# A change to a kernel

A Trainium2 kernel in Tile. Each change is traced through the code before it is run; then its result is given, and at the end why.

## The inputs

The reference program's inputs, by name, type and shape:

~~~text
x: float32 [4, 256, 256]
fside_BxSxS_0: float32 [4, 256, 256]
cond_512: float32 [4, 64]
L0_cond_w: float32 [256]
L0_cond_u: float32 [256]
L0_attn_w_qkv: float32 [256, 8192]
L0_attn_w_z: float32 [256, 4096]
L0_attn_w_b: float32 [256, 32]
L0_attn_w_a: float32 [256, 32]
L0_attn_conv_w: float32 [8192, 4]
L0_attn_dt_bias: float32 [32]
L0_attn_a_log: float32 [32]
L0_attn_norm_w: float32 [128]
L0_attn_w_out: float32 [4096, 256]
L0_cond2_w: float32 [256]
L0_cond2_u: float32 [256]
L0_ffn_gate_w: float32 [64, 256]
L0_ffn_gate_bias: float32 [64]
L0_ffn_w1: float32 [64, 64, 256]
L0_ffn_w2: float32 [64, 256, 64]
L0_ffn_shared_up: float32 [256, 256]
L0_ffn_shared_down: float32 [256, 256]
L1_cond_w: float32 [256]
L1_cond_u: float32 [256]
L1_attn_W_in: float32 [1024, 256]
L1_attn_conv_w: float32 [512, 512]
L1_attn_W_x: float32 [160, 512]
L1_attn_W_dt: float32 [512, 128]
L1_attn_b_dt: float32 [512]
L1_attn_D: float32 [512]
L1_attn_W_out: float32 [256, 512]
L1_cond2_w: float32 [256]
L1_cond2_u: float32 [256]
L1_ffn_w_router: float32 [256, 8]
L1_ffn_w_fc: float32 [8, 256, 256]
L1_ffn_w_proj: float32 [8, 256, 256]
~~~

## The kernel

This version passes the check below. Parts that the changes do not touch are left out, as marked.

~~~python
from contextlib import ExitStack
import numpy as np
import concourse.bass as bass
import concourse.tile as tile
from concourse import mybir
from concourse._compat import with_exitstack
F32 = mybir.dt.float32
F32R = mybir.dt.float32r
BF16 = mybir.dt.bfloat16
AF = mybir.ActivationFunctionType
ALU = mybir.AluOpType
AX = mybir.AxisListType
PSUM = bass.MemoryType.PSUM
DRAM = bass.MemoryType.DRAM
P = 128
B, T, C = 4, 256, 256
NTOK = B * T
NH = 16
BIG = 3.0e38
IDENT, LT, SL, MASK = range(4)
# ... lines 21 to 31 stand in the diff
    c = np.arange(P)[None, :]
    m = np.zeros((P, 4, P), np.float32)
    m[:, IDENT] = r == c
    m[:, LT] = r <= c
    m[:, SL] = r > c
    m[:, MASK] = np.where(r > c, -1.0e30, 0.0)
    return m
def _indicators():
# ... lines 40 to 47 left out
def _rows(a, n=P):
    k = a.shape[0] // n
    return np.ascontiguousarray(a.reshape(k, n, *a.shape[1:]).swapaxes(0, 1))
def _all(a):
    return np.ascontiguousarray(np.broadcast_to(a[None], (P, *a.shape)))
def _lay_out(i):
    d = {}
    d["consts"] = _constants()
    d["indic"] = _indicators()
    d["lower8"] = _lower8()
    d["xT"] = _rows(i["x"].reshape(NTOK, C).T)
    d["fT"] = _rows(i["fside_BxSxS_0"].reshape(NTOK, C).T)
    d["cond"] = _all(i["cond_512"])
    wu = [i[f"{n}_{v}"] for n in ("L0_cond", "L0_cond2", "L1_cond", "L1_cond2") for v in "wu"]
    d["wu"] = np.ascontiguousarray(np.stack(wu).reshape(4, 2, 2, P).transpose(3, 0, 1, 2))
    qkv = _rows(i["L0_attn_w_qkv"])
    kq = [qkv[:, :, at : at + 2048].reshape(P, 2, NH, P) for at in (2048, 0)]
    d["wkq"] = np.ascontiguousarray(np.concatenate(kq, 3).transpose(2, 0, 1, 3))
    wv = qkv[:, :, 4096:].reshape(P, 2, NH, 256)
    d["wv"] = np.ascontiguousarray(wv.transpose(2, 0, 1, 3))
    wz = _rows(i["L0_attn_w_z"]).reshape(P, 2, NH, 256)
    d["wz"] = np.ascontiguousarray(wz.transpose(2, 0, 1, 3))
    wo = i["L0_attn_w_out"].reshape(NH, 2, P, C)
    d["wo"] = np.ascontiguousarray(wo.transpose(0, 2, 1, 3))
    d["wba"] = np.concatenate([_rows(i["L0_attn_w_b"]), _rows(i["L0_attn_w_a"])], 2)
    d["convw"] = _rows(i["L0_attn_conv_w"])
    d["dta"] = _all(np.stack([i["L0_attn_dt_bias"], i["L0_attn_a_log"]]))
# ... lines 75 to 93 left out
def _over(ap, axis, n):
    ap = ap.unsqueeze(axis)
    shape = list(ap.shape)
    shape[axis] = n
    return ap.to_broadcast(shape)
class Unit:
    def __init__(self, group, h, s, at, w):
        self.group, self.h, self.s, self.w = group, h, s, w
        self.tag = f"{h}_{s}"
        self.cols = slice(s * 512, s * 512 + 512)
        self.at = slice(at * 8, at * 8 + 8)
class Group:
    def __init__(self, g):
        self.tag = f"g{g}"
        self.units = []
        for h in range(g * GROUP, g * GROUP + GROUP):
            w = {}
            for s in range(HALVES):
                self.units.append(Unit(self, h, s, len(self.units), w))
class Program:
    def __init__(self, ctx, tc, t):
        self.ctx, self.tc, self.nc, self.t = ctx, tc, tc.nc, t
        nc = self.nc
        keep = self.keep = ctx.enter_context(tc.tile_pool(name="keep", bufs=1))
        def load(name, engine=None):
            src = t[name]
            to = keep.tile(list(src.shape), F32, name=f"sb_{name}", tag=name)
            (engine or nc.sync).dma_start(out=to, in_=src)
            return to
        self.cond = load("cond", nc.scalar)
# ... lines 124 to 131 stand in the diff
        ]
        self.neghalf = keep.tile([P, 4], F32, name="neghalf", tag="neghalf")
        nc.vector.memset(self.neghalf, -0.5)
        self.dram = ctx.enter_context(tc.tile_pool(name="dram", bufs=1, space=DRAM))
        self.rpool = ctx.enter_context(tc.tile_pool(name="rpool", bufs=2))
        self.scr = ctx.enter_context(tc.tile_pool(name="scr", bufs=1))
        self.ratios = [
            self.dram.tile([P, 2, NTOK], F32, name=f"ratio{c}", tag=f"ratio{c}") for c in range(4)
        ]
        self.cond_scalars()
    def split(self, x, hi, lo, first, second):
        if first is self.nc.scalar:
            first.copy(hi, x)
        else:
            first.tensor_scalar(hi, x, 1.0, 0.0, ALU.mult, ALU.add)
        second.tensor_tensor(lo, x, hi.bitcast(F32), ALU.subtract)
    def product(self, ps, pairs, start=True, stop=True):
        n = len(pairs)
        for k, ((ah, al), (bh, bl)) in enumerate(pairs):
            mm = self.nc.tensor.matmul
            mm(ps, ah, bh, start=start and k == 0, stop=False)
            mm(ps, ah, bl, start=False, stop=False)
            mm(ps, al, bh, start=False, stop=stop and k == n - 1)
    def const(self, at):
        return self.ident if at == IDENT else self.consts[:, at, :]
    def cond_scalars(self):
        nc, keep = self.nc, self.keep
        tf = keep.tile([P, B], F32, name="tf", tag="tf")
        nc.vector.tensor_reduce(tf, self.cond, AX.X, ALU.add)
        nc.scalar.activation(tf, tf, AF.Sigmoid)
        tfd = keep.tile([P, B], F32, name="tfd", tag="tfd")
        nc.vector.tensor_scalar(tfd, tf, 0.5, 0.5, ALU.mult, ALU.add)
        self.tfo = keep.tile([P, B], F32, name="tfo", tag="tfo")
        nc.vector.tensor_scalar(self.tfo, tf, 0.2, 0.8, ALU.mult, ALU.add)
        ew = keep.tile([P, 4, 2], F32, name="ew", tag="ew")
        nc.scalar.activation(ew, self.wu[:, :, 0, :], AF.Exp)
        nc.scalar.activation(ew, ew, AF.Exp, scale=-1.0)
        self.decay = keep.tile([P, 4, 2, B], F32, name="decay", tag="decay")
        nc.vector.tensor_tensor(
            self.decay, _over(ew, 3, B), tfd[:, None, None, :].to_broadcast([P, 4, 2, B]), ALU.mult
        )
    def ratio_piece(self, c, cc, b, to=None):
        nc = self.nc
        cols = slice(b * T, b * T + T)
        def new(n):
            return self.scr.tile([P, T], F32, name=f"{n}_{c}_{cc}_{b}", tag=n)
        f = self.rpool.tile([P, T], F32, name=f"f_{c}_{cc}_{b}", tag="f")
        nc.sync.dma_start(out=f, in_=self.t["fT"][:, cc, cols])
        ek, euk = new("ek"), new("euk")
        nc.vector.tensor_scalar_min(ek, f, 30.0)
        nc.scalar.activation(ek, ek, AF.Exp)
        nc.vector.tensor_scalar(euk, f, self.wu[:, c, 1, cc : cc + 1], 30.0, ALU.add, ALU.min)
        nc.scalar.activation(euk, euk, AF.Exp)
        nc.gpsimd.tensor_tensor(euk, euk, ek, ALU.subtract)
        decay = self.decay[:, c, cc, b : b + 1].to_broadcast([P, T])
        def both_ways(src, extra, n):
            fw, bw = new(f"fw{n}"), new("bw")
            nc.vector.tensor_tensor_scan(fw, decay, src, 0.0, ALU.mult, ALU.add)
            nc.vector.tensor_tensor_scan(
                bw[:, ::-1], decay, src[:, ::-1], 0.0, ALU.mult, ALU.add
            )
            nc.gpsimd.tensor_tensor(fw, fw, bw, ALU.add)
# ... lines 194 to 210 left out
    def first_act(self, pool):
# ... lines 212 to 214 left out
        for _, cc, b in self.ratio_pieces(0):
            at = slice(b * T, b * T + T)
            to = self.actT[:, cc, at]
            self.ratio_piece(0, cc, b, to)
            self.split(to, *(a[:, cc, at] for a in self.act), nc.scalar, nc.vector)
    def conditioned(self, c, pool):
        nc = self.nc
        self.actT = pool.tile([P, 2, NTOK], F32, name=f"actT{c}", tag="actT")
        for half in range(2):
            cols = slice(half * 512, half * 512 + 512)
            for cc in range(2):
                ratio = pool.tile([P, 512], F32, name=f"rat{c}_{half}{cc}", tag=f"rat{half}{cc}")
                nc.sync.dma_start(out=ratio, in_=self.ratios[c][:, cc, cols])
                to = self.actT[:, cc, cols]
                nc.scalar.activation(to, self.xT[:, cc, cols], AF.Sigmoid)
                nc.vector.tensor_tensor(to, to, ratio, ALU.mult)
                hi, lo = (a[:, cc, cols] for a in self.act)
                self.split(to, hi, lo, nc.scalar, nc.vector)
    def gates(self, mm, pool):
        nc, keep, scr = self.nc, self.keep, self.scr
        shape = [P, 2, 2, 32, 2]
        def flat(x):
# ... lines 237 to 239 left out
        self.eG = keep.tile(shape, F32, name="eG", tag="eG")
        self.decE = keep.tile(shape, F32, name="decE", tag="decE")
        ps = mm.tile([P, 512], F32, name="gates_ps", tag="mm")
        psv = ps.rearrange("p (t w h) -> p t w h", w=2, h=32)
        for t in range(8):
            for k in range(2):
                nc.tensor.matmul(
                    ps[:, t * 64 : t * 64 + 64],
                    self.actT[:, k, t * P : t * P + P],
                    self.wba[:, k, :],
# ... lines 250 to 253 left out
        dt = self.dta[:, 0, :]
        for t in range(8):
            s, b, n = t // 4, t // 2 % 2, t % 2
            nc.scalar.activation(self.nbeta[:, s, n, :, b], psv[:, t, 0, :], AF.Sigmoid)
            nc.vector.tensor_tensor(y[:, s, n, :, b], psv[:, t, 1, :], dt, ALU.add)
        nc.vector.tensor_scalar_mul(flat(self.nbeta), flat(self.nbeta), -1.0)
        y = flat(y)
# ... lines 261 to 264 left out
        nc.scalar.activation(e, e, AF.Exp)
# ... lines 266 to 268 left out
        nc.vector.tensor_tensor(d, d, z, ALU.add)
# ... lines 270 to 272 left out
        nc.vector.tensor_tensor(w, w, z, ALU.add)
        nc.vector.tensor_tensor(w, w, e, ALU.mult)
        nc.vector.scalar_tensor_tensor(w, y, 0.0, w, ALU.max, ALU.add)
        na = pool.tile([P, 32], F32, name="na", tag="na")
        nc.scalar.activation(na, self.dta[:, 1, :], AF.Exp)
# ... lines 278 to 284 left out
        ps = mm.tile([P, 512], F32, name="rows_ps", tag="mm")
        for s in range(2):
            cols = slice(s * P, s * P + P)
            nc.tensor.matmul(ps[:, cols], y[:, cols], self.const(LT), start=True, stop=True)
        left = scr.tile([P, 2, P], F32, name="Gleft", tag="bw")
        nc.scalar.copy(left, ps[:, :256].rearrange("p (s t) -> p s t", s=2))
        self.G = self.dram.tile([2, P, 3, P], BF16, name="G", tag="G")
        for k in range(3):
            part = pool.tile([P, 2, P], BF16, name=f"G{k}", tag=f"G{k}")
# ... lines 294 to 296 left out
            nc.sync.dma_start(out=self.G[:, :, k, :].rearrange("s r t -> r s t"), in_=part)
        ps = mm.tile([P, 512], F32, name="decay_ps", tag="mm")
        nc.tensor.matmul(ps[:, :256], self.const(LT), y, start=True, stop=True)
        nc.tensor.matmul(ps[:, 256:], self.const(SL), y, start=True, stop=True)
        nc.scalar.activation(flat(self.eG), ps[:, :256], AF.Exp)
        nc.scalar.activation(flat(self.decE), ps[:, 256:], AF.Exp)
    def decay_operands(self, pool):
        nc, keep = self.nc, self.keep
        self.identb = keep.tile([P, P], BF16, name="identb", tag="identb")
# ... lines 306 to 329 stand in the diff
            self.decay_operands(pool)
            self.gates(mm, pool)
        with ExitStack() as es:
            self.psum = es.enter_context(tc.tile_pool(name="psum", bufs=1, space=PSUM))
# ... lines 334 to 361 stand in the diff
        return self.psum.tile(list(shape), F32, name=f"{use}_{u.tag}", tag=use, bufs=BANKS[use])
    def weights(self, u, *names):
        nc = self.nc
        if u.s:
            return
        for name in names:
            raw = self.tile(u, [P, 2, 256], "raw", bufs=2)
            nc.sync.dma_start(out=raw, in_=self.t[name][u.h])
            bufs = 2 if name in TWICE else 1
            u.w[name] = [
                self.tile(u, [P, 2, 256], name + n, bufs=bufs, dtype=F32R) for n in ("hi", "lo")
            ]
            self.split(raw, *u.w[name], nc.gpsimd, nc.gpsimd)
    def convolved(self, u, use, wT, at, ci):
        nc = self.nc
        ps = self.bank(u, use)
        self.linear(ps, wT, at, self.act, u.cols)
        psv = ps.rearrange("p (b t) -> p b t", b=2)
        acc = self.tile(u, [P, 2, T], "acc", ACC)
        nc.scalar.activation(acc, psv, AF.Copy, scale=self.convw[:, ci, 3:4])
        for d in (1, 2, 3):
            nc.vector.scalar_tensor_tensor(
                acc[:, :, d:],
                psv[:, :, : T - d],
                self.convw[:, ci, 3 - d : 4 - d],
                acc[:, :, d:],
                ALU.mult,
                ALU.add,
            )
        return acc
# ... lines 392 to 397 stand in the diff
        heads = slice(2 * h, 2 * h + 2)
        def new(*args, **kw):
# ... lines 400 to 430 stand in the diff
        nc.vector.tensor_scalar(q2, ss[:, :, :, 1], 1e-6 * P, 1e-12 * P, ALU.mult, ALU.add)
        u.qeps = new([P, 2, 2, 2], "qeps", PENDING + 1)
# ... lines 433 to 470 stand in the diff
        for n in range(2):
            ps = self.bank(u, "prepare")
            for b in range(2):
                nc.tensor.matmul(
                    ps[:, b * 256 : b * 256 + 256],
                    kq[n][:, b, 0, :],
                    kq[n][:, b].rearrange("p j d -> p (j d)"),
                    start=True,
# ... lines 479 to 488 stand in the diff
            nc.sync.dma_start(out=u.group.Rd[at, u.at, :], in_=u.R[at, :, at])
        yield
    def urgent(self, steps):
        while True:
            with self.tc.high_priority(URGENT):
                if next(steps, self) is self:
                    return
            yield
    def invert(self, g):
        nc = self.nc
        def new(name, shape=(P, 32, 32), bufs=1, tag=None):
            name, tag = f"{name}_{g.tag}", tag or name
            return self.ap.tile(list(shape), F32, name=name, tag=tag, bufs=bufs)
        R = new("Rt")
# ... lines 503 to 509 stand in the diff
            size = shape[1] * shape[2]
            tmp = new("tmp", (P, 256))[:, :size].rearrange("p (i c) -> p i c", c=m + 1)
            below = Y[:, m + 1 :, : m + 1]
            nc.vector.tensor_tensor(
                tmp,
                R[:, m + 1 :, m : m + 1].to_broadcast(shape),
                Y[:, m : m + 1, : m + 1].to_broadcast(shape),
                ALU.mult,
            )
# ... lines 519 to 525 stand in the diff
                at = slice(32 * q, 32 * q + 32)
# ... lines 527 to 532 stand in the diff
        def new(*args, **kw):
# ... lines 534 to 540 stand in the diff
            at = slice(32 * q, 32 * q + 32)
            nc.sync.dma_start(out=T64[at, :, at], in_=T32[at])
        def small(lo, size):
            return lv().rearrange("p a d -> p (a d)")[lo : lo + size, : 8 * size].rearrange(
                "p (a d) -> p a d", a=8
            )
# ... lines 547 to 560 stand in the diff
            ps = small(a.start, 32)
            blocks(ps, U[b], X32[b])
            nc.scalar.copy(X[a, :, b], ps)
        b = quarter[1]
        ps = small(32, 32)
# ... lines 566 to 591 stand in the diff
        nc.scalar.copy(X[a, :, b], ps)
        yield
# ... lines 594 to 607 stand in the diff
                nc.tensor.matmul(ps[:, p, :], lhsT(p), rhs[:, p, :], start=True, stop=True)
            return ps
        def vob(x):
            return x.rearrange("p v b d -> p (v b) d")
        def vb(x):
            return x.rearrange("p (v b) d -> p v b d", v=2)
        def norm(n):
            rs = new([P, 4], "rs", 2)
            on = vob(o[:, n])
            for p in range(4):
                self.square(u, on[:, p, :], rs[:, p : p + 1])
            qeps = u.qeps[:, n].rearrange("p v b -> p (v b)")
            nc.vector.scalar_tensor_tensor(rs, rs, 1.0 / P, qeps, ALU.mult, ALU.add)
            nc.gpsimd.tensor_tensor(rs, rs, self.neghalf, ALU.pow)
            nc.gpsimd.tensor_tensor(on, on, _over(rs, 2, P), ALU.mult)
        ps = problems(lambda p: X[:, p, :], vob(vo[0]))
        vn = new([P, 4, P], "vn", VN)
        nc.scalar.copy(vn, ps)
        V0 = new([P, 2, 2, P], "rest", RE)
        nc.vector.tensor_tensor(
# ... lines 628 to 651 stand in the diff
        yield
        def with_state(j):
            ps = lv()
            flat = ps.rearrange("p q d -> p (q d)")
# ... lines 656 to 662 stand in the diff
                )
            return ps.rearrange("p (b v) d -> p v b d", b=2)
        ps = with_state(0)
        rest = new([P, 4, P], "rest", RE)
        for v in range(2):
            for b in range(2):
# ... lines 669 to 675 stand in the diff
                )
# ... lines 677 to 719 stand in the diff
            for k in range(rhs[0].shape[1])
        ]
        self.product(ps, pairs, start, stop)
    def ranks(self, pool, x, lower8):
        nc = self.nc
        gt = pool.tile([P, 8, 8, 8], F32, name="rk_gt", tag="rk_gt")
        eq = pool.tile([P, 8, 8, 8], F32, name="rk_eq", tag="rk_eq")
        rank = pool.tile([P, 8, 8], F32, name="rk", tag="rk")
        other, own = _over(x, 2, 8), _over(x, 3, 8)
        nc.vector.tensor_tensor(gt, other, own, ALU.is_gt)
        nc.vector.tensor_tensor(eq, other, own, ALU.is_equal)
        nc.vector.tensor_tensor(eq, eq, _over(lower8, 1, 8), ALU.mult)
        nc.vector.tensor_tensor(gt, gt, eq, ALU.add)
        nc.vector.tensor_reduce(rank, gt, AX.X, ALU.add)
        return rank
    def logits(self, pool, w, n):
        ps = pool.tile([P, 512], F32, name="logits", tag="tr")
# ... lines 737 to 746 left out
    def by_expert(self, psp, pool, w, n):
        nc = self.nc
        wT = pool.tile([n, NTOK], F32, name="wT", tag="wT")
        for half in range(2):
            ps = psp.tile([P, 512], F32, name=f"wT_ps{half}", tag="tr")
            for t in range(4):
                nc.tensor.transpose(
                    ps[:n, t * P : t * P + P], w[:, half * 4 + t, :], self.const(IDENT)
                )
            nc.scalar.copy(wT[:, half * 512 : half * 512 + 512], ps[:n, :])
        return wT
    def add_to_x(self, acc):
        for (cc, half), ps in acc.items():
            to = self.xT[:, cc, half * 512 : half * 512 + 512]
            self.nc.vector.tensor_tensor(to, to, ps, ALU.add)
    def weighted_square(self, pool, ps, wb, name):
# ... lines 763 to 769 left out
        parts = [pool.tile([P, 512], F32R, name=f"hw{n}_{name}", tag=f"hw{n}") for n in ("hi", "lo")]
        self.split(hw, *parts, nc.scalar, nc.gpsimd)
        return parts
    def parts(self, pool, x, name, first, second, **kw):
        shape = list(x.shape)
        hl = [pool.tile(shape, F32R, name=f"{name}{n}", tag=f"{kw.get('tag', name)}{n}") for n in ("hi", "lo")]
        self.split(x, *hl, first, second)
        return hl
    def down(self, acc, hw, w, **kw):
        for cc in range(2):
            at = slice(cc * P, cc * P + P)
            self.product(acc[cc], [([x[:, at] for x in w], hw)], **kw)
    def rows_out(self, wT, n, name):
        rows = self.nc.dram_tensor(name, (n, NTOK), F32, kind="Internal").ap()
        self.nc.sync.dma_start(out=rows, in_=wT)
        return rows
    def experts64(self, between):
        nc, tc, t = self.nc, self.tc, self.t
        with ExitStack() as es:
            fp = es.enter_context(tc.tile_pool(name="fp", bufs=1))
            self.conditioned(1, fp)
            wp = es.enter_context(tc.tile_pool(name="fw", bufs=3))
            hp = es.enter_context(tc.tile_pool(name="fh", bufs=4))
            accp = es.enter_context(tc.tile_pool(name="facc", bufs=1, space=PSUM))
            psp = es.enter_context(tc.tile_pool(name="fps", bufs=2, space=PSUM))
            def load(name):
                to = fp.tile(list(t[name].shape), F32, name=f"sb_{name}", tag=name)
                nc.sync.dma_start(out=to, in_=t[name])
                return to
# ... lines 799 to 801 left out
            def new(name, shape=(P, 8, 64)):
                return fp.tile(list(shape), F32, name=name, tag=name)
# ... lines 804 to 837 left out
            rows = self.rows_out(self.by_expert(psp, fp, sb, 64), 64, "rows64")
            acc = {
# ... lines 840 to 844 left out
            for m in range(2):
                for half, cols in enumerate(halves):
# ... lines 847 to 849 left out
                    to = [acc[cc, half] for cc in range(2)]
                    self.down(to, hw, [x[:, m, :] for x in sdnT], start=m == 0, stop=False)
            for q in range(8):
                w12 = wp.tile([P, 4, 2, C], F32, name=f"w12_{q}", tag="w12")
                nc.sync.dma_start(out=w12, in_=t["w12"][q])
                for j in range(4):
                    pair = 4 * q + j
# ... lines 857 to 864 left out
                    for half, cols in enumerate(halves):
# ... lines 866 to 869 left out
                        to = [acc[cc, half] for cc in range(2)]
# ... lines 871 to 874 left out
    def gated_mix(self):
        nc, tc, t = self.nc, self.tc, self.t
        with ExitStack() as es:
            wp = es.enter_context(tc.tile_pool(name="gm", bufs=1))
            self.conditioned(2, wp)
            psp = es.enter_context(tc.tile_pool(name="gmps", bufs=4, space=PSUM))
            def load(name):
                to = wp.tile(list(t[name].shape), F32, name=f"sb_{name}", tag=name)
                nc.sync.dma_start(out=to, in_=t[name])
                return to
# ... lines 885 to 888 left out
            xi = [wp.tile([P, 4, NTOK], F32R, name=f"xi{n}", tag=f"xi{n}") for n in ("hi", "lo")]
            y = [wp.tile([P, 4, 512], F32R, name=f"y{n}", tag=f"y{n}") for n in ("hi", "lo")]
            zs = wp.tile([P, 4, NTOK], F32, name="zsl1", tag="zsl1")
# ... lines 892 to 894 left out
                    ps = psp.tile([P, 512], F32, name=f"in{m}{half}", tag="ps")
# ... lines 896 to 900 left out
            for half, cols in enumerate(halves):
                for m in range(4):
                    ps = psp.tile([P, 512], F32, name=f"mix{m}{half}", tag="ps")
# ... lines 904 to 909 left out
                for cc in range(2):
                    ps = psp.tile([P, 512], F32, name=f"out{cc}{half}", tag="ps")
                    self.linear(ps, woutT, cc, y, slice(0, 512))
                    self.add_to_x({(cc, half): ps})
    def experts8(self):
        nc, tc, t = self.nc, self.tc, self.t
        with ExitStack() as es:
            fp = es.enter_context(tc.tile_pool(name="ep", bufs=1))
            self.conditioned(3, fp)
            wp = es.enter_context(tc.tile_pool(name="ew", bufs=3))
            hp = es.enter_context(tc.tile_pool(name="eh", bufs=4))
            accp = es.enter_context(tc.tile_pool(name="eacc", bufs=1, space=PSUM))
            psp = es.enter_context(tc.tile_pool(name="eps", bufs=2, space=PSUM))
# ... lines 923 to 932 left out
            nc.vector.tensor_tensor(lg, lg, _over(m8, 2, 8), ALU.subtract)
            nc.scalar.activation(lg, lg, AF.Exp)
            nc.vector.tensor_tensor(lg, lg, rank, ALU.mult)
            nc.vector.tensor_reduce(m8, lg, AX.X, ALU.add)
            nc.vector.reciprocal(m8, m8)
            nc.vector.tensor_tensor(lg, lg, _over(m8, 2, 8), ALU.mult)
            rows = self.rows_out(self.by_expert(psp, fp, lg, 8), 8, "rows8")
            acc = {
                (cc, half): accp.tile([P, 512], F32, name=f"eacc{cc}{half}", tag=f"acc{cc}{half}")
                for cc in range(2)
                for half in range(2)
            }
            for e in range(8):
                w = wp.tile([P, 2, 2, C], F32, name=f"fcpj{e}", tag="fcpj")
                nc.sync.dma_start(out=w, in_=t["fcpj"][e])
                we = self.parts(wp, w, f"fcpj{e}", nc.gpsimd, nc.vector, tag="we")
                wb = hp.tile([P, NTOK], F32, name=f"ewb{e}", tag="wb")
                nc.sync.dma_start(out=wb, in_=rows[e : e + 1, :].to_broadcast([P, NTOK]))
                for half in range(2):
                    cols = slice(half * 512, half * 512 + 512)
                    for m in range(2):
                        name = f"e{e}{half}{m}"
                        ps = psp.tile([P, 512], F32, name=f"h{name}", tag="h")
                        self.linear(ps, [x[:, 0] for x in we], m, self.act, cols)
                        hw = self.weighted_square(hp, ps, wb[:, cols], name)
                        self.down(
                            [acc[cc, half] for cc in range(2)],
# ... lines 960 to 963 left out
                        )
            self.add_to_x(acc)
    def spread(self, c, at, step):
        out = {}
        for n, piece in enumerate(self.ratio_pieces(c)):
            out.setdefault(at + n * step, []).append(lambda p=piece: self.ratio_piece(*p))
        return out
# ... lines 971 to 978 stand in the diff
def kernel(**inputs):
    import concourse.bacc as bacc
    from concourse.bass_utils import run_bass_kernel_spmd
    arrays = _lay_out({k: np.asarray(v) for k, v in inputs.items()})
    nc = bacc.Bacc("TRN2", target_bir_lowering=False, num_devices=1)
    t = {
        k: nc.dram_tensor(f"in_{k}", a.shape, mybir.dt.from_np(a.dtype), kind="ExternalInput").ap()
        for k, a in arrays.items()
# ... lines 987 to 990 left out
    r = run_bass_kernel_spmd(nc, [{f"in_{k}": a for k, a in arrays.items()}], core_ids=[0])
    got = np.asarray(r.results[0]["out_x"])
    return np.ascontiguousarray(got.transpose(1, 0, 2).reshape(C, NTOK).T).reshape(B, T, C)
~~~

## The check

Each version is built for the chip and then run in the instruction-level simulator with its race detector on. The run must end, and the outputs must be finite and agree with the reference within bounds. A version can fail by a data race, a semaphore race, a deadlock, NaN or inf, wrong values, a read of memory that it has not written, or a refusal by the build. The simulator fills memory that was never written with NaN and refuses most reads of bytes that still belong to an earlier tile. Tile gives a tile its slot at its first write; tiles of one tag take their slots in the order in which the code first writes them, while other ready work may be reordered; a deadlock over slots is found when the kernel is built.

## Change 1, to the kernel above

~~~diff
--- before.py
+++ after.py
@@ -21,11 +21,13 @@
 GROUP, HALVES = 2, 2
 UNITS = GROUP * HALVES
 PENDING = 8
-VO, ACC, VN, TWICE = 1, 2, 1, ("wkq",)
-OO, RE, ST, ZS = 1, 1, 1, 1
-BANKS = {"prepare": 2, "complete": 3, "finish": 3}
-AHEAD = 5
-EARLY = 1
+VO, ACC, VN, TWICE = 2, 2, 1, ("wkq",)
+OO, RE, ST, ZS = 2, 1, 1, 1
+BANKS = {"keys": 1, "prepare": 2, "values": 1, "complete": 1, "finish": 2, "output": 1}
+AHEAD = 7
+KEPT, BACK, KQ = 3, 2, 2
+KEPT_SHAPES = {"attn0": (P, 4, P), "attn1": (P, 4, P), "kq": (P, 2, 2, P), "k_tok": (P, 2, P)}
+EARLY = 2
 URGENT = None
 def _constants():
     r = np.arange(P)[:, None]
@@ -124,8 +126,6 @@
         self.wu = load("wu", nc.scalar)
         self.xT = load("xT", nc.scalar)
         self.convw = load("convw")
-        self.wba = load("wba", nc.scalar)
-        self.dta = load("dta", nc.scalar)
         self.normw = load("normw", nc.scalar)
         self.act = [
             keep.tile([P, 2, NTOK], F32R, name=f"act{n}", tag=f"act{n}") for n in ("hi", "lo")
@@ -306,24 +306,30 @@
         self.maskb = keep.tile([P, P], BF16, name="maskb", tag="maskb")
         nc.vector.tensor_copy(self.identb, self.const(IDENT))
         nc.vector.tensor_copy(self.maskb, self.const(MASK))
-        self.gl = [keep.tile([P, P], BF16, name=f"gl{n}", tag=f"gl{n}") for n in range(2)]
-        self.gr = [keep.tile([P, 512], BF16, name=f"gr{n}", tag=f"gr{n}") for n in range(2)]
+        self.gl = [keep.tile([P, P], BF16, name=f"gl{n}", tag=f"gl{n}") for n in range(4)]
+        self.gr = [keep.tile([P, 512], BF16, name=f"gr{n}", tag=f"gr{n}") for n in range(4)]
         self.T64 = [keep.tile([P, 8, 64], F32, name=f"T64_{n}", tag=f"T64_{n}") for n in range(2)]
         indic = pool.tile([32, 512], F32, name="indic", tag="indic")
         nc.sync.dma_start(out=indic, in_=self.t["indic"])
-        for n in range(2):
+        self.ones = keep.tile([P, 1], F32, name="ones", tag="ones")
+        nc.gpsimd.memset(self.ones, 1.0)
+        for n in range(4):
             nc.gpsimd.memset(self.gl[n], 0.0)
             nc.gpsimd.memset(self.gl[n][:3, :], 1.0)
             nc.gpsimd.memset(self.gr[n], 0.0)
             nc.scalar.copy(self.gr[n][:32, :], indic)
+        for n in range(2):
             nc.gpsimd.memset(self.T64[n][:64], 0.0)
     def attention(self, between):
         nc, tc = self.nc, self.tc
         with tc.tile_pool(name="mm0", bufs=2, space=PSUM) as mm, tc.tile_pool(
             name="first", bufs=1
         ) as pool:
-            self.consts = pool.tile([P, 4, P], F32, name="consts", tag="consts")
-            nc.sync.dma_start(out=self.consts, in_=self.t["consts"])
+            def load(name):
+                to = pool.tile(list(self.t[name].shape), F32, name=name, tag=name)
+                nc.sync.dma_start(out=to, in_=self.t[name])
+                return to
+            self.consts, self.wba, self.dta = load("consts"), load("wba"), load("dta")
             self.ident = self.keep.tile([P, P], F32, name="ident", tag="ident")
             nc.gpsimd.tensor_copy(self.ident, self.consts[:, IDENT, :])
             self.first_act(pool)
@@ -334,28 +340,51 @@
             self.ap = es.enter_context(tc.tile_pool(name="ap", bufs=1))
             groups = [Group(g) for g in range(NH // GROUP)]
             units = [u for g in groups for u in g.units]
+            self.kept = [
+                [
+                    {
+                        name: self.dram.tile(list(shape), F32, name=f"{name}_{h}_{x}", tag=f"{name}_{h}_{x}")
+                        for name, shape in KEPT_SHAPES.items()
+                    }
+                    for h in range(NH)
+                ]
+                for x in range(HALVES)
+            ]
             def together(*streams):
                 streams = list(streams)
                 while streams:
                     streams = [x for x in streams if next(x, self) is not self]
-            for u in units[:UNITS]:
-                together(self.prepare(u))
-            more = (x for u in units[UNITS:AHEAD] for x in self.prepare(u))
-            together(self.urgent(self.invert(groups[0])), more)
-            for n in range(len(units) + 1):
+            def prepared(n):
+                if units[n].s == 0:
+                    yield from self.urgent(self.decays(units[n : n + HALVES]))
+                yield from self.prepare(units[n])
+            together(self.keys(units[0]))
+            for n in range(UNITS):
+                together(prepared(n), self.keys(units[n + 1]))
+            more = (x for n in range(UNITS, AHEAD) for x in prepared(n))
+            keys = (x for n in range(UNITS, AHEAD) for x in self.keys(units[n + 1]))
+            together(self.urgent(self.invert(groups[0])), more, keys)
+            for n in range(len(units) + 2):
                 streams = []
-                if n:
+                if n > 1:
+                    streams.append(self.output(units[n - 2]))
+                if 0 < n <= len(units):
                     streams.append(self.finish(units[n - 1]))
                 if n < len(units):
                     streams.append(self.complete(units[n]))
+                    streams.append(self.values(units[n]))
                 g, last = divmod(n + EARLY, UNITS)
                 if last == 0 and 0 < g < len(groups):
                     streams.append(self.urgent(self.invert(groups[g])))
                 if n + AHEAD < len(units):
-                    streams.append(self.prepare(units[n + AHEAD]))
+                    streams.append(prepared(n + AHEAD))
+                if n + AHEAD + 1 < len(units):
+                    streams.append(self.keys(units[n + AHEAD + 1]))
                 together(*streams)
-                for f in between.get(n, ()):
-                    f()
+                if between.get(n):
+                    with tc.issue_after(self.latest):
+                        for f in between[n]:
+                            f()
     def tile(self, u, shape, name, bufs=1, dtype=F32):
         return self.ap.tile(shape, dtype, name=f"{name}_{u.tag}", tag=name, bufs=bufs)
     def bank(self, u, use, shape=(P, 512)):
@@ -392,6 +421,36 @@
     def square(self, u, x, total):
         sq = self.tile(u, [P, P], "sq")
         self.nc.scalar.activation(sq, x, AF.Square, accum_out=total)
+    def decays(self, units):
+        nc = self.nc
+        for u in units:
+            u.decays = []
+            for n in range(2):
+                at = 2 * u.s + n
+                gl, gr = self.gl[at], self.gr[at]
+                rows = self.G[u.s, n * 64 + 4 * u.h : n * 64 + 4 * u.h + 4]
+                nc.sync.dma_start(out=gl[3:15, :], in_=rows.rearrange("p k t -> (p k) t"))
+                nc.sync.dma_start(
+                    out=gr[:3, :].rearrange("k (p t) -> k p t", p=4),
+                    in_=rows.rearrange("p k t -> k p t"),
+                )
+                ps = self.bank(u, "prepare", (P, 4, P))
+                nc.tensor.matmul(ps, self.identb, _over(self.maskb, 1, 4), start=True, stop=False)
+                flat = ps.rearrange("p q d -> p (q d)")
+                nc.tensor.matmul(flat, gl, gr, start=False, stop=True)
+                u.decays.append(self.tile(u, [P, 4, P], f"attn{n}", KEPT))
+                nc.scalar.activation(u.decays[n], ps, AF.Exp)
+        yield
+    def keys(self, u):
+        nc, h = self.nc, u.h
+        self.weights(u, "wkq")
+        u.kq = [self.tile(u, [P, 2, 2, P], f"kq{n}", KQ) for n in range(2)]
+        for j, first in enumerate((NH, 0)):
+            acc = self.convolved(u, "keys", u.w["wkq"], j, first + h)
+            for n in range(2):
+                nc.scalar.activation(u.kq[n][:, :, j, :], acc[:, :, n * P : n * P + P], AF.Silu)
+            yield
+        nc.sync.dma_start(out=self.kept[u.s][h]["kq"], in_=u.kq[1])
     def prepare(self, u):
         nc, h, s = self.nc, u.h, u.s
         ident = self.const(IDENT)
@@ -400,31 +459,23 @@
             return self.tile(u, *args, **kw)
         if u is u.group.units[0]:
             u.group.Rd = self.tile(u.group, [P, 32, 32], "Rd")
-            u.group.ninv = self.tile(u.group, [P, 32], "ninv", 2)
-        self.weights(u, "wkq")
-        kq = [new([P, 2, 2, P], f"kq{n}", (1, PENDING)[n]) for n in range(2)]
-        u.kq = kq[1]
-        for j, first in enumerate((NH, 0)):
-            acc = self.convolved(u, "prepare", u.w["wkq"], j, first + h)
-            for n in range(2):
-                nc.scalar.activation(kq[n][:, :, j, :], acc[:, :, n * P : n * P + P], AF.Silu)
-            yield
-        ss = new([P, 2, 2, 2], "ss", 2)
-        u.k_tok = new([P, 2, P], "k_tok", PENDING)
+        kq = u.kq
+        k_tok = new([P, 2, P], "k_tok", KQ)
+        sums = self.bank(u, "prepare")
+        for b in range(2):
+            nc.tensor.transpose(sums[:, b * P : b * P + P], kq[0][:, b, 0, :], ident)
+        nc.scalar.copy(k_tok, sums[:, : 2 * P].rearrange("p (b d) -> p b d", b=2))
+        nc.sync.dma_start(out=self.kept[s][h]["k_tok"], in_=k_tok)
+        ss = sums[:, 2 * P : 2 * P + 8].rearrange("p (n b j) -> p n b j", n=2, b=2)
         for n in range(2):
-            ps = self.bank(u, "prepare")
+            sq = new([P, 2, 2, P], "sq")
+            nc.scalar.activation(sq, kq[n], AF.Square)
             for b in range(2):
                 for j in range(2):
-                    at = (2 * b + j) * P
-                    nc.tensor.transpose(ps[:, at : at + P], kq[n][:, b, j, :], ident)
-            for b in range(2):
-                for j in range(2):
-                    at = (2 * b + j) * P
-                    self.square(u, ps[:, at : at + P], ss[:, n, b, j : j + 1])
-            if n == 0:
-                psv = ps.rearrange("p (b j d) -> p b j d", b=2, j=2)
-                nc.scalar.copy(u.k_tok, psv[:, :, 0, :])
-            yield
+                    nc.tensor.matmul(
+                        ss[:, n, b, j : j + 1], sq[:, b, j, :], self.ones, start=True, stop=True
+                    )
+        yield
         k2, n1, n2 = (new([P, 2, 2], name, 2) for name in ("k2", "n1", "n2"))
         nc.vector.tensor_scalar_add(k2, ss[:, :, :, 0], 1e-6)
         q2 = new([P, 2, 2], "q2", 2)
@@ -433,38 +484,18 @@
         nc.gpsimd.tensor_copy(u.qeps, _over(q2, 2, 2))
         nc.vector.reciprocal(n2, k2)
         nc.gpsimd.tensor_tensor(n1, k2, self.neghalf.rearrange("p (n b) -> p n b", n=2), ALU.pow)
-        u.n = new([P, 2, 2, 2], "n", PENDING + 1)
-        nc.gpsimd.tensor_copy(u.n, _over(n1, 2, 2))
-        nc.gpsimd.tensor_tensor(
-            u.group.ninv[:, u.at].rearrange("p (n v b) -> p n v b", n=2, v=2),
-            _over(k2, 2, 2),
-            _over(n1, 2, 2),
-            ALU.mult,
-        )
+        u.minus = new([P, 2, 2], "minus", PENDING + 1)
+        nc.vector.scalar_tensor_tensor(u.minus, k2, -1.0, n1, ALU.mult, ALU.mult)
         c1 = new([P, 2, 2, 2], "c1", 2)
         nc.gpsimd.tensor_tensor(c1, _over(n2, 2, 2), self.nbeta[:, s, :, heads, :], ALU.mult)
         u.cE = new([P, 2, 2], "cE", PENDING + 1)
         nc.gpsimd.tensor_tensor(u.cE, c1[:, 0], self.decE[:, s, 0, heads, :], ALU.mult)
-        u.eGN = new([P, 2, 2], "eGN", PENDING + 1)
-        nc.gpsimd.tensor_tensor(u.eGN, u.n[:, 1], self.eG[:, s, 1, heads, :], ALU.mult)
+        u.eG = self.eG[:, s, 1, heads, :]
         yield
         u.R = new([P, 8, P], "R", PENDING)
-        u.attn = [new([P, 4, P], f"attn{n}", PENDING) for n in range(2)]
-        ps = [self.bank(u, "prepare", (P, 4, P)) for n in range(2)]
+        attn = u.decays
         for n in range(2):
-            rows = self.G[s, n * 64 + 4 * h : n * 64 + 4 * h + 4]
-            nc.sync.dma_start(out=self.gl[n][3:15, :], in_=rows.rearrange("p k t -> (p k) t"))
-            nc.sync.dma_start(
-                out=self.gr[n][:3, :].rearrange("k (p t) -> k p t", p=4),
-                in_=rows.rearrange("p k t -> k p t"),
-            )
-            nc.tensor.matmul(ps[n], self.identb, _over(self.maskb, 1, 4), start=True, stop=False)
-            flat = ps[n].rearrange("p q d -> p (q d)")
-            nc.tensor.matmul(flat, self.gl[n], self.gr[n], start=False, stop=True)
-        for n in range(2):
-            nc.scalar.activation(u.attn[n], ps[n], AF.Exp)
-        for n in range(2):
-            at = u.attn[n]
+            at = attn[n]
             c = c1[:, n].rearrange("p v b -> p (v b)")
             nc.gpsimd.tensor_tensor(at, at, _over(c, 2, P), ALU.mult)
         yield
@@ -479,10 +510,11 @@
                     stop=True,
                 )
             psv = ps.rearrange("p (b j d) -> p b j d", b=2, j=2)
-            at = u.attn[n].rearrange("p (v b) d -> p v b d", v=2)
+            at = attn[n].rearrange("p (v b) d -> p v b d", v=2)
             r = u.R[:, 4 * n : 4 * n + 4].rearrange("p (v b) d -> p v b d", v=2)
             nc.vector.tensor_tensor(r, _over(psv[:, :, 0, :], 1, 2), at, ALU.mult)
             nc.vector.tensor_tensor(at, _over(psv[:, :, 1, :], 1, 2), at, ALU.mult)
+            nc.sync.dma_start(out=self.kept[s][h][f"attn{n}"], in_=attn[n])
             yield
         for q in range(4):
             at = slice(32 * q, 32 * q + 32)
@@ -503,7 +535,7 @@
         nc.vector.transpose(R, g.Rd.rearrange("p a i -> p i a"))
         Y = new("Y")
         nc.gpsimd.memset(Y, 0.0)
-        nc.vector.transpose(Y.rearrange("p i c -> p (i c)")[:, ::33], g.ninv)
+        nc.gpsimd.memset(Y.rearrange("p i c -> p (i c)")[:, ::33], 1.0)
         yield
         for m in range(31):
             shape = [P, 31 - m, m + 1]
@@ -519,7 +551,7 @@
             nc.vector.tensor_tensor(below, below, tmp, ALU.add)
             if m % 3 == 2:
                 yield
-        g.T32, g.X32 = new("T32", tag="Rt"), new("X32")
+        g.T32, g.X32 = new("T32"), new("X32")
         nc.vector.transpose(g.X32.rearrange("p a i -> p i a"), Y)
         for u in g.units:
             for q in range(4):
@@ -527,6 +559,27 @@
                 nc.sync.dma_start(out=u.R[at, :, at], in_=g.X32[at, u.at, :])
         nc.vector.transpose(g.T32.rearrange("p a c -> p c a"), Y.rearrange("p i c -> p c i"))
         yield
+    def values(self, u):
+        nc, h = self.nc, u.h
+        self.weights(u, "wv")
+        vo = u.vo = [self.tile(u, [P, 2, 2, P], f"vo{n}", VO) for n in range(2)]
+        for v in range(2):
+            acc = self.convolved(u, "values", u.w["wv"], v, 2 * NH + 2 * h + v)
+            nc.scalar.activation(acc, acc, AF.Silu)
+            yield
+            ps = self.bank(u, "values")
+            for n in range(2):
+                for b in range(2):
+                    at = (2 * n + b) * P
+                    nc.tensor.transpose(
+                        ps[:, at : at + P], acc[:, b, n * P : n * P + P], self.const(IDENT)
+                    )
+            psv = ps.rearrange("p (n b d) -> p n b d", n=2, b=2)
+            for n in range(2):
+                for b in range(2):
+                    scale = u.minus[:, n, b : b + 1]
+                    nc.scalar.activation(vo[n][:, v, b], psv[:, n, b], AF.Copy, scale=scale)
+            yield
     def complete(self, u):
         nc, h, s, g = self.nc, u.h, u.s, u.group
         ident = self.const(IDENT)
@@ -534,7 +587,10 @@
             return self.tile(u, *args, **kw)
         def lv():
             return self.bank(u, "complete", (P, 4, P))
-        self.weights(u, "wv")
+        u.back = {}
+        for name, shape in KEPT_SHAPES.items():
+            u.back[name] = new(list(shape), f"back_{name}", BACK)
+            nc.sync.dma_start(out=u.back[name], in_=self.kept[s][h][name])
         X, X32, T32 = u.R, g.X32[:, u.at, :], g.T32[:, u.at, :]
         T64 = self.T64[s]
         for q in range(2):
@@ -547,14 +603,13 @@
         def blocks(out, lhsT, rhs):
             for a in range(8):
                 nc.tensor.matmul(out[:, a, :], lhsT[:, a, :], rhs[:, a, :], start=True, stop=True)
-        n = u.n.rearrange("p n v b -> p (n v b)")
         U = new([P, 8, 32], "U")
         quarter = [slice(32 * q, 32 * q + 32) for q in range(4)]
         for a, b in ((0, 1), (2, 3)):
             a, b = quarter[a], quarter[b]
             ps = small(b.start, 32)
             blocks(ps, X[a, :, b], T32[a])
-            nc.vector.tensor_tensor(U[b], ps, _over(n[b], 2, 32), ALU.mult)
+            nc.scalar.copy(U[b], ps)
         yield
         for a, b in ((0, 1), (2, 3)):
             a, b = quarter[a], quarter[b]
@@ -566,26 +621,10 @@
         blocks(ps, X32[b], U[b])
         nc.scalar.copy(T64[b, :, :32], ps)
         yield
-        vo = u.vo = [new([P, 2, 2, P], f"vo{n}", VO) for n in range(2)]
-        def values(v):
-            acc = self.convolved(u, "complete", u.w["wv"], v, 2 * NH + 2 * h + v)
-            nc.scalar.activation(acc, acc, AF.Silu)
-            ps = self.bank(u, "complete")
-            for n in range(2):
-                for b in range(2):
-                    at = (2 * n + b) * P
-                    nc.tensor.transpose(ps[:, at : at + P], acc[:, b, n * P : n * P + P], ident)
-            psv = ps.rearrange("p (n b d) -> p n b d", n=2, b=2)
-            for n in range(2):
-                nc.scalar.activation(vo[n][:, v], psv[:, n], AF.Copy, scale=-1.0)
-        values(0)
-        yield
         a, b = slice(0, 64), slice(64, 128)
         ps = small(64, 64)
         blocks(ps, X[a, :, b], T64[a])
-        nc.vector.tensor_tensor(T64[b], ps, _over(n[b], 2, 64), ALU.mult)
-        yield
-        values(1)
+        nc.scalar.copy(T64[b], ps)
         yield
         ps = small(0, 64)
         blocks(ps, T64[b], X[b, :, b])
@@ -594,14 +633,12 @@
     def finish(self, u):
         nc, h, s = self.nc, u.h, u.s
         ident = self.const(IDENT)
-        heads = slice(2 * h, 2 * h + 2)
         def new(*args, **kw):
             return self.tile(u, *args, **kw)
         def lv():
             return self.bank(u, "finish", (P, 4, P))
-        self.weights(u, "wz", "wo")
         X, vo = u.R, u.vo
-        o = new([P, 2, 2, 2, P], "o", OO)
+        o = u.o = new([P, 2, 2, 2, P], "o", OO)
         def problems(lhsT, rhs):
             ps = lv()
             for p in range(4):
@@ -628,24 +665,17 @@
             V0.rearrange("p b v d -> p v b d"), vb(ps), _over(u.cE, 3, P), ALU.mult
         )
         yield
-        zs = new([P, 2, 512], "zs", ZS)
-        def gate(v):
-            ps = self.bank(u, "finish")
-            self.linear(ps, u.w["wz"], v, self.act, u.cols)
-            nc.scalar.activation(zs[:, v, :], ps, AF.Silu)
-        gate(0)
-        yield
         state = new([P, 2, 2, P], "state", ST)
         by_batch = [x.rearrange("p v d -> p (v d)") for x in (V0[:, 0], V0[:, 1])]
         ps = lv()
         flat = ps.rearrange("p q d -> p (q d)")
         for b in range(2):
             nc.tensor.matmul(
-                flat[:, b * 256 : b * 256 + 256], u.k_tok[:, b, :], by_batch[b], start=True, stop=True
+                flat[:, b * 256 : b * 256 + 256], u.back["k_tok"][:, b, :], by_batch[b], start=True, stop=True
             )
         nc.scalar.copy(state.rearrange("p b v d -> p (b v) d"), ps)
         yield
-        ps = problems(lambda p: u.attn[0][:, p, :], vn)
+        ps = problems(lambda p: u.back["attn0"][:, p, :], vn)
         nc.scalar.copy(vob(o[:, 0]), ps)
         yield
         norm(0)
@@ -656,7 +686,7 @@
             for b in range(2):
                 nc.tensor.matmul(
                     flat[:, b * 256 : b * 256 + 256],
-                    u.kq[:, b, j, :],
+                    u.back["kq"][:, b, j, :],
                     state[:, b].rearrange("p v d -> p (v d)"),
                     start=True,
                     stop=True,
@@ -669,7 +699,7 @@
                 nc.vector.scalar_tensor_tensor(
                     rest[:, 2 * v + b, :],
                     ps[:, v, b, :],
-                    u.eGN[:, v, b : b + 1],
+                    u.eG[:, v, b : b + 1],
                     vo[1][:, v, b, :],
                     ALU.mult,
                     ALU.add,
@@ -677,43 +707,48 @@
         yield
         qs = with_state(1)
         yield
-        gate(1)
-        yield
         ps = problems(lambda p: X[:, 4 + p, :], rest)
         vn = new([P, 4, P], "vn", VN)
         nc.scalar.copy(vn, ps)
         yield
-        eG1 = self.eG[:, s, 1, heads, :]
         qs_sb = new([P, 4, P], "rest", RE)
-        nc.vector.tensor_tensor(vb(qs_sb), qs, _over(eG1, 3, P), ALU.mult)
-        ps = problems(lambda p: u.attn[1][:, p, :], vn)
+        nc.vector.tensor_tensor(vb(qs_sb), qs, _over(u.eG, 3, P), ALU.mult)
+        ps = problems(lambda p: u.back["attn1"][:, p, :], vn)
         nc.vector.tensor_tensor(vob(o[:, 1]), ps, qs_sb, ALU.add)
         yield
         norm(1)
         yield
-        ps_out = []
+    def output(self, u):
+        nc = self.nc
+        self.weights(u, "wz")
+        if not u.s:
+            u.w["wo"] = self.tile(u, [P, 2, 256], "wo")
+            nc.sync.dma_start(out=u.w["wo"], in_=self.t["wo"][u.h])
+        zs = self.tile(u, [P, 2, 512], "zs", ZS)
         for v in range(2):
-            ps = self.bank(u, "finish")
+            ps = self.bank(u, "output")
+            self.linear(ps, u.w["wz"], v, self.act, u.cols)
+            nc.scalar.activation(zs[:, v, :], ps, AF.Silu)
+            yield
+        for v in range(2):
+            ps = self.bank(u, "output")
             for b in range(2):
                 for n in range(2):
                     at = (2 * b + n) * P
-                    nc.tensor.transpose(ps[:, at : at + P], o[:, n, v, b, :], ident)
+                    nc.tensor.transpose(ps[:, at : at + P], u.o[:, n, v, b, :], self.const(IDENT))
             z = zs[:, v, :]
             nc.vector.scalar_tensor_tensor(z, ps, self.normw, z, ALU.mult, ALU.mult)
-            parts = [new([P, 512], f"o{n}", dtype=F32R) for n in ("hi", "lo")]
-            self.split(z, *parts, nc.scalar, nc.gpsimd)
             yield
-            for cc in range(2):
-                if v == 0:
-                    ps_out.append(self.bank(u, "finish"))
-                at = slice(cc * P, cc * P + P)
-                pair = ([x[:, v, at] for x in u.w["wo"]], parts)
-                self.product(ps_out[cc], [pair], start=v == 0, stop=v == 1)
+        for cc in range(2):
+            ps = self.bank(u, "output")
+            at = slice(cc * P, cc * P + P)
+            for v in range(2):
+                nc.tensor.matmul(
+                    ps, u.w["wo"][:, v, at], zs[:, v, :], start=v == 0, stop=v == 1
+                )
+            to = self.xT[:, cc, u.cols]
+            self.latest = nc.vector.tensor_tensor(to, to, ps, ALU.add).ins
             yield
-        for cc, ps in enumerate(ps_out):
-            to = self.xT[:, cc, u.cols]
-            nc.vector.tensor_tensor(to, to, ps, ALU.add)
-        yield
     def linear(self, ps, wT, at, rhs, cols, start=True, stop=True):
         pairs = [
             ([x[:, k, at * P : at * P + P] for x in wT], [x[:, k, cols] for x in rhs])
@@ -971,8 +1006,8 @@
 @with_exitstack
 def program(ctx: ExitStack, tc: tile.TileContext, t, out):
     p = Program(ctx, tc, t)
-    p.attention({**p.spread(1, 2, 1), **p.spread(2, 14, 1)})
-    p.experts64(p.spread(3, 4, 2))
+    p.attention(p.spread(1, 6, 2))
+    p.experts64({**p.spread(2, 0, 4), **p.spread(3, 2, 4)})
     p.gated_mix()
     p.experts8()
     tc.nc.sync.dma_start(out=out, in_=p.xT)
~~~

### Trace

1. The diff, hunk by hunk.
 - Constants: `VO` and `OO` become 2, `BANKS` gets six uses, `AHEAD` 7, `EARLY` 2; `KEPT`, `BACK`, `KQ` and `KEPT_SHAPES` are new.
 - Init: `wba` and `dta` leave `keep`; `attention` loads them into pool `first`.
 - `decay_operands`: four `gl`/`gr` instead of two, and a new `ones`.
 - `attention`: DRAM tiles `kept`, new streams `keys`, `values`, `output`, two extra trips, `issue_after`.
 - New `decays` and `keys`. `prepare` uses matmul sums in PSUM, gains `minus`, loses `n`, `ninv` and `eGN`.
 - `invert`: unit diagonal, own tag `T32`. `complete`: loads `back`, plain copies. `finish` loses gate and projection, which `output` takes with fp32 `wo`.
 - `program`: ratio pieces for c=2 move into `experts64`.

2. PSUM count. The uses are 1+2+1+1+2+1 = 8 banks. `mm0` is closed by its `with` before `psum` opens. Eight of eight fits.

3. SBUF in `ap` plus `keep`, in KiB. `attn` −20, `kq0` +2, `kq1` −12, `k_tok` −6, `back_*` +14, `vo` +4, `o` +4, `T32` +4, `sq` +1.5, `wo` pair −2, output `hi/lo` −4, `gl`/`gr` +2.5, `wba`/`dta` −0.75. The attention phase shrinks by about 13. Later phases see `keep` grow by under 2, small, and their total cannot be formed from the printed lines.

4. Moved names. `self.wba` and `self.dta` are read in `gates`, which runs inside the `first` pool's `with`. Later `self.const(IDENT)` returns `self.ident`, which lives in `keep`. No printed reader outlives the pool.

5. Algebra. Formerly Y started from diagonal `ninv` = k2·k2^-0.5, so its columns carried D(ninv), and each merge undid one factor with `n`. Now `gpsimd.memset(...[:, ::33], 1.0)` sets 32 diagonal positions 0, 33, ..., 1023, after the zero memset, an overlap Tile orders. The copies in `complete` drop `n`. Is the factor restored? X is lhsT, so its partition is the input token; `minus = k2 * -1.0 * n1` scales `vo` rows by token and replaces `scale=-1.0`. Old chunk 1: ninv·(n·eG·ps − V) = eG·ps − ninv·V. New: `eG*ps + vo[1]`, with `vo[1]` = −ninv·V. The two agree.

6. Sums. `sq[:, b, j, :]` is [d, token] as lhsT and `ones` is [128,1], so the output is [token, 1], one column of `sums` at 256..263. The transposes occupy 0..255. Each sum is a complete group with start and stop, so clearing bits in this bank breaks no partial sum; the Trainium skill's PSUM page says `first_mm` clears bits and not data. Readers of `ss` are `nc.vector.tensor_scalar_add` and `nc.vector.tensor_scalar`; `qeps`, `n1` and `c1` on GpSimd read SBUF copies. GpSimd never meets PSUM here. The `k_tok` copy against the next matmul in the same bank is a tracked same-tensor pair.

7. Stream order, first trips. Units 0..3 are two heads by two halves. `keys(0)` runs to its end, then n=0: `decays(0,1)`, `prepare(0)` with `keys(1)`; n=3 makes `keys(4)`. Next come `prepared` 4..6 with `keys` 5..7, and main trip 0 has `prepared(7)` and `keys(8)`. Every unit gets keys once and before its prepare; unit 7's decays come with unit 6.

8. Do `keys` 5..7 run ahead into a deadlock? They yield twice per unit while `prepare` yields about six times, so `keys(6)` wants the `kq` slot of unit 4 before `prepare(4)` is fully written in code. It may hold `acc` and the `keys` bank meanwhile. `prepare(4)` takes neither; it uses `prepare` banks, `sq`, `k_tok`, `attn` and `R` (units 0..7 have eight slots). It finishes and releases `kq`. No loop.

9. Is steady state safe? `R` of n+7 needs `finish(n-1)`, same trip. `finish(n-1)` needs `values(n-1)` and `complete(n-1)` from the previous trip. `values` shares `acc` with `keys`: `keys(n+8)` waits for `prepare(n+6)`, whose `R` waits for `finish(n-2)`, and that reaches back a trip each time. `sq` is shared by `prepare` and `norm`; `prepare(n+7)` writes it before needing `R`, with banks released by `prepare(n+6)` or, at s=0, by `decays`. All chains point backwards.

10. `Rd` has one slot. `prepare(8)` at trip 1 first writes group 2's `Rd`, yet `invert(1)`, reader of group 1's, comes at trip 2. The DMA waits for the transpose into `Rt`. That needs `prepare` 4..7 (done by trip 0) and `Rt` free from `invert(0)`, whose `T32` no longer shares the tag. Its final `T32`/`X32` wait for `complete(3)` at trip 3, which needs nothing from `prepare(8)`. The wait ends.

11. Remaining slots. `attn` KEPT 3: `decays(6,7)` needs 4's slot, released by `prepare(4)`'s DMA. `back` 2: `complete(n)` takes n−2's, freed by `finish(n-2)` at trip n−1. `o` 2: `finish(n-1)` beside `output(n-2)`. `minus`, `cE`, `qeps` hold nine, n−1..n+7. `finish` banks: `qs` plus one `problems`; the vn copy frees the second, `qs_sb` the first.

12. DRAM spill. `kept[u.s][h]` is filled for `kq` by `keys` after its last yield, for `k_tok` and `attn` in `prepare`, all seven or more trips before `complete` loads `back`. These are tracked pool tiles, so the DMA read waits for the write; the Trainium skill's DMA page says only the full completion semaphore orders them, and Tile places it. The names `attn0_0_0` and `k_tok_0_0` occur for both SBUF and DRAM tiles; names already repeat for every `sq` and bank in one unit, though whether repetition across memories matters is not printed.

13. Last trips. With 64 units, n runs to 65: n=64 does `finish(63)` and `output(62)`, n=65 `output(63)`. `wz` and `wo` load at s=0 and the shared `w` serves s=1. `wo` is [128,2,256] from `t["wo"][h]`, shape matching.

14. `between`. c=1 falls on n=6..20, when `self.latest` exists since n=2; the added edges point from later vector work to an earlier add. In `experts64`, keys 0..28 and 2..30 are disjoint and below 32; the consuming line is left out. `ratios[2]` is then ready before `gated_mix`.

15. Forecast. No fault was met. The riskiest new access is the `back` read of spilled `attn`; `nc.sync.dma_start(out=self.kept[s][h][f"attn{n}"], in_=attn[n])` in `prepare`, as a tracked DRAM tile, closes it. Residual doubt lies in slot ordering across the new streams and the reused names. The version should pass.

Verdict before the run: it passes the check (chance of passing: 80 in 100).

### Result

The version passed the check.

## Why change 1 passed

A near version produced NaN or inf:

~~~text
NonfiniteError: ratio3_83 has 32768 nan elements, 50%
~~~

From that version to this one:

~~~diff
--- before.py
+++ after.py
@@ -1008,5 +1008,5 @@
     p = Program(ctx, tc, t)
     p.attention(p.spread(1, 6, 2))
-    p.experts64({**p.spread(2, 2, 4), **p.spread(3, 4, 4)})
+    p.experts64({**p.spread(2, 0, 4), **p.spread(3, 2, 4)})
     p.gated_mix()
     p.experts8()
~~~

The schedule of the deferred ratio pieces could most easily have broken. `{**p.spread(2, 0, 4), **p.spread(3, 2, 4)}` keeps it right. `spread` gives each piece the key `at + n * step`, and each ratio has eight pieces: two `cc` by four `b`, as the slices in `first_act` show. The keys are 0, 4, ..., 28 and 2, 6, ..., 30, disjoint, and all below 32. In `experts64`, `pair = 4 * q + j` runs from 0 to 31. The line that consumes `between` there is left out; the message fits a lookup by `pair`.

The near version differs only in that call. `p.spread(3, 4, 4)` gives 4, 8, ..., 32, and 32 has no pair, so the last piece of ratio 3 (likely `cc` 1, `b` 3) never ran. `conditioned(3)` reads [128, 512] at a time; the missing 256 columns are 128 x 256 = 32768 elements, half, exactly as "32768 nan elements, 50%" says. The name `ratio3_83` points to `self.ratios[3]`. In the kernel before the change, `p.spread(3, 4, 2)` ended at 18.

The deciding rule is that a key beyond the last trip is silently dropped: `between.get(n)` in `attention` shows it in print, and for `experts64` the message bears it out. The simulator's NaN fill of unwritten memory shows it. What the chip would read there is not run.

The trace in hindsight. Step 14 decided it: of "disjoint and below 32", the near version's keys 2..30 and 4..32 keep the first half and break the second, though the step rested on the left-out consumer line. Step 13 is false: "With 64 units, n runs to 65". 16 heads by 2 halves give 32 units, so n runs to 33; `finish(31)` falls at 32 and `output(31)` at 33, and c=1's keys 6..20 still fit. Step 1's "two extra trips" holds only against the unit count: the loop ran `len(units) + 1` trips before, so the change adds one. Step 12 is false in "all seven or more trips before": units 0 to 6 are prepared before trip 0, and `complete(0)` comes in trip 0. The DRAM tile dependency orders them. The pass settles, for build and simulator, step 12's doubt over names shared by SBUF and DRAM tiles and step 15's doubt over slot ordering.

To carry over. When deferred work is rescheduled by a key of start plus index times step, compute the last key against the last trip of the loop that consumes it, and check that merged dictionaries share no key.
